# A change to a kernel

A Trainium2 kernel in raw Bass. Each change is traced through the code before it is run; then its result is given, and at the end why.

## The inputs

From the reference program:

~~~python
kernel_name = 'mk_flamingo_gated_d1_seqx_r4_f274e8'
~~~

The reference program's inputs, by name, type and shape:

~~~text
x: float32 [4, 512, 256]
ctx_1024: float32 [4, 512, 256]
g_xattn: float32 [1]
g_ffn: float32 [1]
L0_xattn_igate_kernel: float32 [768, 4]
L0_xattn_igate_bias: float32 [4]
L0_xattn_fgate_kernel: float32 [768, 4]
L0_xattn_fgate_bias: float32 [4]
L0_xattn_outnorm_scale: float32 [256]
L0_ffn_gate_w: float32 [9, 256]
L0_ffn_dyn_gate_w: float32 [8, 128, 256]
L0_ffn_dyn_up_w: float32 [8, 128, 256]
L0_ffn_dyn_down_w: float32 [8, 256, 128]
L0_ffn_sh_gate_w: float32 [1, 512, 256]
L0_ffn_sh_up_w: float32 [1, 512, 256]
L0_ffn_sh_down_w: float32 [1, 256, 512]
~~~

## The kernel

This version passes the check below. Parts that the changes do not touch are left out, as marked.

~~~python
import concourse.bass as bass
from concourse import mybir
from contextlib import ExitStack
def gated_mlstm_moe_block(nc, A, out):
    fp32, f32r, bf16, i32 = (mybir.dt.float32, mybir.dt.float32r, mybir.dt.bfloat16, mybir.dt.int32)
    ALU = mybir.AluOpType
    ACT = mybir.ActivationFunctionType
    AX = mybir.AxisListType
    P = 128
    B, SEQ, HD = 4, 512, 256
    NH, DH = 4, 64
    DA = DH + 1
    NC = SEQ // P
    NT = B * NC
    T = B * SEQ
    KH = HD // P
    E, EI = 8, 128
    SI = 512
    IC = SI // P
    CAP = 320
    EJ = 3
    EROWS = [128, 128, 64]
    NV = 5
    AHEAD = 14
    GAP = 2
    SHIFT = 4096.0
    DVE_HOT = (2, 2, 2, 3)
    HS = SEQ // 2
    NG = IC * 2
    HSTATS = (9, 17, 25, 30, 33)
    HNORM = (10, 18, 26, 31, 34)
    ADDX = (11, 19, 27, 32)
    STATS2 = (13, 21, 29, 35)
    NORM2 = (14, 22, 30, 36)
    X2T = (15, 23, 31, 37)
    ROUTE = (17, 25, 33, 38)
    CHOOSE = (18, 26, 34, 39)
    PICK = (19, 27, 35, 40)
    COUNT = (20, 28, 36, 41)
    CAPAC = (21, 29, 37, 42)
    ONEHOT = (22, 30, 38, 43)
    LISTS = (23, 31, 38, 45)
    GATEUP = (18, 26, 34, 42)
    DOWN = (24, 32, 40, 48)
    DSTEP = 2
    LAST = DOWN[B - 1] + DSTEP * NC + 1
    QSCALE = float(DH) ** -0.5
    NEG = -1.0e30
    ctx = ExitStack()
    with ctx:
        def sb(name, shape, dt=fp32):
            return ctx.enter_context(nc.sbuf_tensor(name, shape, dt))
        def sem(name):
            return ctx.enter_context(nc.semaphore(name))
        def bank(name):
            return ctx.enter_context(nc.psum_tensor(name, [P, 512], fp32))
        def order(h):
            return (h % 2) * 2 + h // 2
        def due(t, starts, count=1, every=1):
            return [(b, i) for b in range(B) for i in range(count) if starts[b] + i * every == t]
        def due_half(t, starts):
            return [(b, i) for b, i in due(t, starts, 2) if b < B - 1] + [(B - 1, 0)] * (starts[B - 1] == t)
        head_parts = [(b, 0, NC) for b in range(B - 1)] + [(B - 1, 0, NC // 2), (B - 1, NC // 2, NC)]
        def bc(ap, axis, n):
            ap = ap.unsqueeze(axis)
            shape = list(ap.shape)
            shape[axis] = n
            return ap.to_broadcast(shape)
        xs = sb("xs", [P, NT, HD])
        v_aug = sb("v_aug", [P, NT, NH, DA])
        kT = sb("kT", [P, KH, T])
        qT = sb("qT", [P, KH, T])
        x2T = sb("x2T", [P, KH, T])
        normed = sb("normed", [P, 2, NC, HD])
        wgu_sh = sb("wgu_sh", [P, 2, KH, SI])
        wd_sh = sb("wd_sh", [P, IC, HD])
        wgu_dyn = sb("wgu_dyn", [P, 2, E, KH, EI])
        wd_dyn = sb("wd_dyn", [P, E, HD])
        w_route = sb("w_route", [P, KH, E + 1])
        w_gates = sb("w_gates", [P, 3 * KH, 2 * NH])
        b_rows = sb("b_rows", [P, 2])
        w_rows = sb("w_rows", [P, 2 * KH, 2, 8, NH])
        g_pair = sb("g_pair", [P, 2])
        tanh_g = sb("tanh_g", [P, 2])
        half_gf = sb("half_gf", [P, 1])
        out_scale = sb("out_scale", [P, HD])
        ident = sb("ident", [P, P])
        ident_b = sb("ident_b", [P, P], bf16)
        tri_b = sb("tri_b", [P, P], bf16)
        ones_b = sb("ones_b", [P, P], bf16)
        causal_b = sb("causal_b", [P, NH, P], bf16)
        iota1 = sb("iota1", [P, P], bf16)
        tri_e = sb("tri_e", [P, E, E])
        row_of = sb("row_of", [P, NH, 32])
        head_of = sb("head_of", [P, NH])
        rep_of = sb("rep_of", [P, 8])
        is_a = sb("is_a", [P, 1])
        is_m = sb("is_m", [P, 1])
        is_hi = sb("is_hi", [P, 1])
        is_lo = sb("is_lo", [P, 1])
        hi_less_lo = sb("hi_less_lo", [P, 1])
        m_head = sb("m_head", [P, NH])
        a_head = sb("a_head", [P, NH])
        parity = sb("parity", [P, 2])
        par_sel = sb("par_sel", [P, P])
        pair_row = sb("pair_row", [P, B, 2])
        m_half = sb("m_half", [P, 16])
        act_sh = sb("act_sh", [P, 2, IC, SEQ])
        fmin, fabs, parts, u_row, w_row, n_row, av, av_lo = (act_sh[:, i // IC, i % IC, :] for i in range(2 * IC))
        fexp, av_hi = parts, fabs.bitcast(f32r)
        sig = sb("sig", [P, 2, SEQ])
        a_row, negm = sig[:, 0, :], sig[:, 1, :]
        m_row = sb("m_row", [P, SEQ])
        dec_row = sb("dec_row", [P, NC])
        dec_sel = sb("dec_sel", [P, B, 2, NC])
        dl = sb("dl", [P, SEQ], f32r)
        dr = sb("dr", [P, NC, NH, P], f32r)
# ... lines 118 to 161 left out
        before = sb("before", [P, NC, E])
# ... lines 163 to 207 left out
        def x2T_bank(b, k):
            return (s0_ps, s1_ps)[k] if b == B - 1 else t_ps
        def route_bank(b):
            return x2T_bank(b, 0)[:, 0:NC * (E + 1)].rearrange("p (c e) -> p c e", c=NC)
        near_ps = h_ps[:, 0:NH * DA].rearrange("p (h d) -> p h d", h=NH)
        csum_ps = t_ps[:, 64:64 + NC * E].rearrange("p (c e) -> p c e", c=NC)
        slots_ps = t_ps[:, 128:128 + E * EJ * NV]
        x2_dram = nc.dram_tensor("x2_rows", (T, HD), fp32, kind="Internal").ap()
# ... lines 216 to 233 left out
        gate_w_ready = sem("gate_w_ready")
        var1_ready, rstd1_ready = sem("var1_ready"), sem("rstd1_ready")
        scale1_ready, q_ready = sem("scale1_ready"), sem("q_ready")
        qT_psum, qT_act, qT_dve = sem("qT_psum"), sem("qT_act"), sem("qT_dve")
        gates_psum, gf_ready, gi_ready = sem("gates_psum"), sem("gf_ready"), sem("gi_ready")
        softplus_ready = sem("softplus_ready")
        mrow_ready, exps_ready = sem("mrow_ready"), sem("exps_ready")
        drows_ready = sem("drows_ready")
        decsel_ready = sem("decsel_ready")
        cols_psum, cols_ready = sem("cols_psum"), sem("cols_ready")
        d_psum, dexp_ready = sem("d_psum"), sem("dexp_ready")
        scores_psum = sem("scores_psum")
        c_ready, far_ready, near_psum = sem("c_ready"), sem("far_ready"), sem("near_psum")
        uv_ready, state_ready, heads_ready = sem("uv_ready"), sem("state_ready"), sem("heads_ready")
        hvar_ready, hrstd_ready, z_ready, x1_ready = (
            sem("hvar_ready"), sem("hrstd_ready"), sem("z_ready"), sem("x1_ready"))
        hscale_ready, scale2_ready = sem("hscale_ready"), sem("scale2_ready")
        var2_ready, rstd2_ready, x2_ready = sem("var2_ready"), sem("rstd2_ready"), sem("x2_ready")
        x2T_psum, x2T_ready = sem("x2T_psum"), sem("x2T_ready")
        route_psum, route_read = sem("route_psum"), sem("route_read")
        lsh_ready, ex_ready = sem("lsh_ready"), sem("ex_ready")
        valid_ready, csum_psum, csum_read = sem("valid_ready"), sem("csum_psum"), sem("csum_read")
        t9_ready, e9_ready = sem("t9_ready"), sem("e9_ready")
        pk_ready, val_ready = sem("pk_ready"), sem("val_ready")
        onehot_ready, onehot_pool, slots_psum, slots_read = sem("onehot_ready"), sem("onehot_pool"), sem("slots_psum"), sem("slots_read")
        gu_psum, sig_ready, act_ready = sem("gu_psum"), sem("sig_ready"), sem("act_ready")
        y_psum, o_ready = sem("y_psum"), sem("o_ready")
        x2_stored = [sem(f"x2_stored{b}") for b in range(B)]
        o_stored = [sem(f"o_stored{b}") for b in range(B)]
        slots_ready = sem("slots_ready")
        gathered = [sem(f"gathered{e}") for e in range(E)]
        xgT_psum, xgT_ready = sem("xgT_psum"), sem("xgT_ready")
        dg_psum, du_psum, dsig_ready, dact_ready = (
            sem("dg_psum"), sem("du_psum"), sem("dsig_ready"), sem("dact_ready"))
        dy_psum, ys_ready = sem("dy_psum"), sem("ys_ready")
        added = sem("added")
        block = ctx.enter_context(nc.Block())
        @block.sync
        def _(sp):
            for b in range(B):
                sp.dma_start(xs[:, b * NC:(b + 1) * NC, :], x_v[b]).then_inc(x_in[b], 16)
                sp.dma_start(kT[:, :, b * SEQ:(b + 1) * SEQ], kT_v[b]).then_inc(k_in[b], 16)
            for b in range(B):
                sp.dma_start(v_aug[:, b * NC:(b + 1) * NC, :, 0:DH].rearrange("p c h d -> p (c h) d"),
                             v_v[b]).then_inc(v_in, 16)
            sp.wait_ge(ones_ready, 2)
            sp.dma_start(out[T:T + P, :], state[:, 0, :, :].rearrange("p i d -> p (i d)")[:, 0:HD]).then_inc(
                spare_zero, 16)
            sp.dma_start(wgu_sh[:, :, :, :], A["wgu_sh"]).then_inc(w_sh_in, 16)
            sp.dma_start(wd_sh[:, :, :], A["wd_sh"]).then_inc(w_sh_in, 16)
            sp.dma_start(wgu_dyn[:, :, :, :, :], A["wgu_dyn"]).then_inc(w_dyn_in, 16)
            sp.dma_start(wd_dyn[:, :, :], A["wd_dyn"]).then_inc(w_dyn_in, 16)
            for t in range(LAST):
                for b, _ in due(t, NORM2):
                    sp.wait_ge(x2_ready, b + 1)
                    sp.dma_start(x2_v[b], normed[:, b % 2, :, :]).then_inc(x2_stored[b], 16)
                for b, _ in due(t - DSTEP * NC, DOWN):
                    sp.wait_ge(o_ready, NC * (b + 1))
                    sp.dma_start(out_v[b], xs[:, b * NC:(b + 1) * NC, :]).then_inc(o_stored[b], 16)
            for b in range(B):
                sp.wait_ge(x2_stored[b], 16)
                sp.wait_ge(o_stored[b], 16)
            sp.wait_ge(added, 16 * E * EJ)
        @block.gpsimd
        def _(pool):
            done = [0]
            def step(ins):
                done[0] += 1
                ins.then_inc(pool_step, 1)
                pool.wait_ge(pool_step, done[0])
            pool.memset(m_half[:, :], -0.5)
            pool.memset(ones_b[:, :], 1.0)
            pool.memset(tri_b[:, :], 1.0)
            pool.memset(causal_b[:, :, :], 0.0)
            pool.memset(tri_e[:, :, :], 1.0)
            pool.memset(row_of[:, :, :], 0.0)
            pool.memset(slots[:, :, :, :], 0.0)
            pool.memset(carry[:, :], 0.0)
            pool.memset(carry_b[:, :], 0.0)
            pool.memset(keep9[:, :, :], 1.0)
            step(pool.memset(ident[:, :], 0.0))
            pool.affine_select(out=ident[:, :], in_=ident[:, :], compare_op=ALU.not_equal, fill=1.0, base=0,
                               pattern=[[-1, P]], channel_multiplier=1)
            step(pool.affine_select(out=row_of[:, :, :], in_=row_of[:, :, :], compare_op=ALU.not_equal, fill=1.0,
                                    base=0, pattern=[[-1, NH], [-4, 32]], channel_multiplier=1))
            pool.tensor_copy(ident_b[:, :], ident[:, :])
            pool.affine_select(out=tri_b[:, :], in_=tri_b[:, :], compare_op=ALU.is_ge, fill=0.0, base=0,
                               pattern=[[1, P]], channel_multiplier=-1)
            pool.affine_select(out=causal_b[:, :, :], in_=causal_b[:, :, :], compare_op=ALU.is_ge, fill=NEG, base=0,
                               pattern=[[0, NH], [1, P]], channel_multiplier=-1)
            pool.affine_select(out=tri_e[:, :, :], in_=tri_e[:, :, :], compare_op=ALU.is_gt, fill=0.0, base=0,
                               pattern=[[1, E], [-1, E]], channel_multiplier=0)
            pool.iota(iota1[:, :], pattern=[[1, P]], base=1, channel_multiplier=0,
                      allow_small_or_imprecise_dtypes=True)
            pool.iota(spare_row[:, :], pattern=[[0, 1]], base=T - int(SHIFT), channel_multiplier=1,
                      allow_small_or_imprecise_dtypes=True)
            pool.iota(val[:, :, 0:1], pattern=[[0, NT * E], [0, 1]], base=-int(SHIFT), channel_multiplier=NT,
                      allow_small_or_imprecise_dtypes=True)
            pool.iota(val[:, :, 1:2].rearrange("p (n e) v -> p n (e v)", e=E), pattern=[[1, NT], [0, E]],
                      base=0, channel_multiplier=0,
                      allow_small_or_imprecise_dtypes=True).then_inc(consts_ready, 1)
            def rsqrt(m, src, dst, ready, count, signal):
                pool.wait_ge(ready, count)
                pool.tensor_tensor(dst[:, 0:m], src[:, 0:m], m_half[:, 0:m], ALU.pow).then_inc(signal, 1)
            def scaled_v(n):
                b, c = divmod(n, NC)
                if n >= 2:
                    pool.wait_ge(near_psum, n - 1)
                pool.tensor_tensor(uv[:, n % 2, :, :], v_aug[:, n, :, :], bc(u_t[:, c, b, :], 2, DA),
                                   ALU.mult).then_inc(uv_ready, 1)
            def add_x(b, i):
                c = slice(i * NC // 2, (i + 1) * NC // 2)
                pool.wait_ge(z_ready, 2 * b + i + 1)
                if b == 0 and i == 0:
                    pool.wait_ge(tanh_ready, 1)
                z = heads[:, b % 2, c, :, 0:DH]
                xb = xs[:, b * NC:(b + 1) * NC, :].rearrange("p c (h d) -> p c h d", h=NH)[:, c, :, :]
                step(pool.tensor_tensor(z, z, bc(out_scale[:, :].rearrange("p (h d) -> p h d", h=NH), 1, NC // 2),
                                        ALU.mult))
                pool.tensor_tensor(xb, z, xb, ALU.add).then_inc(x1_ready, 1)
            def one_hots(b, c):
                pool.wait_ge(pk_ready, b + 1)
                if b >= 1:
                    pool.wait_ge(slots_psum, b)
                for m in range(c * E, (c + 1) * E):
                    last = pool.tensor_scalar(onehot[:, m, :], iota1[:, :], pk[:, m:m + 1], None, ALU.is_equal)
                last.then_inc(onehot_pool, 1)
# ... lines 361 to 366 left out
            scaled_v(0)
            for t in range(LAST):
                if t % 2 == 1 and (t + 1) // 2 < NT:
                    scaled_v((t + 1) // 2)
                for p, (b, c0, c1) in enumerate(head_parts):
                    if HSTATS[p] == t:
                        g = slice(c0 * NH, c1 * NH)
                        rsqrt((c1 - c0) * NH, var_eps[:, g], rstd[:, g], hvar_ready, p + 1, hrstd_ready)
                for u in due_half(t, ADDX):
                    add_x(*u)
                for b, _ in due(t, STATS2):
                    rsqrt(NC, var2, rstd2, var2_ready, b + 1, rstd2_ready)
                for b, _ in due(t, CAPAC):
                    for c in range(DVE_HOT[b], NC):
                        one_hots(b, c)
            def gather(first, last):
                for i in range(first, min(last, E * EJ)):
                    e, j = divmod(i, EJ)
                    pool.indirect_dma_start(
                        out=rows[e][0:EROWS[j], j, :], out_offset=None, in_=x2_dram[:, :],
                        in_offset=bass.IndirectOffsetOnAxis(ap=slot_g[0:EROWS[j], i:i + 1], axis=0),
                        bounds_check=T - 1, oob_is_err=False).then_inc(gathered[e], 16)
            def scatter_add(e):
                if e == 0:
                    pool.wait_ge(slots_ready, 2)
                pool.wait_ge(ys_ready, e + 1)
                if e >= 1:
                    pool.wait_ge(added, 16 * EJ * e)
                for j in range(EJ):
                    pool.indirect_dma_start(
                        out=out[:, :], out_offset=bass.IndirectOffsetOnAxis(
                            ap=slot_s[0:EROWS[j], e * EJ + j:e * EJ + j + 1], axis=0),
                        in_=rows[e][0:EROWS[j], j, :], in_offset=None,
                        bounds_check=T + P - 1, oob_is_err=True, compute_op=ALU.add).then_inc(added, 16)
# ... lines 401 to 411 left out
        def _(act):
            done = [0]
            def step(ins):
                done[0] += 1
                ins.then_inc(act_step, 1)
                act.wait_ge(act_step, done[0])
# ... lines 418 to 447 left out
            for c in range(NC):
                s = slice(c * P, (c + 1) * P)
                if c >= 1:
                    act.activation(w_row[:, s], negm[:, s], ACT.Exp, bias=m_row[:, c * P - 1:c * P])
                last = act.activation(u_row[:, s], a_row[:, s], ACT.Exp, bias=negm[:, (c + 1) * P - 1:(c + 1) * P])
            last.then_inc(exps_ready, 1)
            act.wait_ge(parts_ready, 1)
            act.wait_ge(row_masks_ready, 1)
            act.activation(dl[:, :], parts[:, :], ACT.Identity, scale=is_a[:, :], bias=is_m[:, :])
            act.activation(dr[:, :, order(0), :], parts[:, :].rearrange("p (c s) -> p c s", c=NC), ACT.Identity,
                           scale=m_head[:, 0:1], bias=a_head[:, 0:1]).then_inc(dl_ready, 1)
            act.wait_ge(cols_psum, 1)
            for dst, src, c0 in ((u_t, s0_ps, 0), (w_t, d_ps, 1), (n_t, h_ps, 0)):
                act.copy(dst[:, c0:NC, :, :],
                         src[:, :].rearrange("p (c b r) -> p c b r", c=NC, b=B)[:, c0:NC, :, 0:NH])
            act.copy(dec_t[:, :, :, :].rearrange("p b a c -> p (b a c)"), y_ps[:, 0:B * 2 * NC]).then_inc(cols_ready, 1)
            act.wait_ge(small_in, 16 * 5)
            act.activation(tanh_g[:, :], g_pair[:, :], ACT.Tanh).then_inc(tanh_ready, 1)
            def decay(n):
                act.wait_ge(d_psum, n + 1)
                if n >= 2:
                    act.wait_ge(c_ready, n - 1)
                act.activation(dexp[:, n % 2, :], d_ps[:, :], ACT.Exp).then_inc(dexp_ready, 1)
            def norm_heads(b, i):
                hb = heads[:, b % 2, :, :, :].rearrange("p c h d -> p (c h) d")
                act.wait_ge(hscale_ready, b + 1)
                for g in range(i * NC * NH // 2, (i + 1) * NC * NH // 2):
                    last = act.activation(hb[:, g, 0:DH], hb[:, g, 0:DH], ACT.Identity, scale=hscale[:, g:g + 1],
                                          bias=hshift[:, g:g + 1])
                last.then_inc(z_ready, 1)
            def norm_rows(b):
                act.wait_ge(scale2_ready, b + 1)
                if b >= 2:
                    act.wait_ge(x2_stored[b - 2], 16)
                    act.wait_ge(x2T_psum, KH * (b - 1))
                for c in range(NC):
                    last = act.activation(normed[:, b % 2, c, :], xs[:, b * NC + c, :], ACT.Identity,
                                          scale=scale2[:, c:c + 1], bias=shift2[:, c:c + 1])
                last.then_inc(x2_ready, 1)
            def copy_x2T(b, k):
                act.wait_ge(x2T_psum, KH * b + k + 1)
                act.copy(x2T[:, k, b * SEQ:(b + 1) * SEQ], x2T_bank(b, k)[:, :]).then_inc(x2T_ready, 1)
            def copy_route(b):
                act.wait_ge(route_psum, b + 1)
                if b >= 2:
                    act.wait_ge(t9_ready, b - 1)
                act.copy(logit[:, b % 2, :, :], route_bank(b)).then_inc(route_read, 1)
            def gate_sigmoid(b, i):
                m = NG * b + i
                act.wait_ge(gu_psum, m + 1)
                if m >= 2:
                    act.wait_ge(act_ready, m - 1)
                act.activation(sig[:, m % 2, 0:HS], gu_ps[m % 2][:, 0:HS], ACT.Tanh, scale=0.5).then_inc(sig_ready, 1)
            for t in range(LAST):
                if t % 2 == 0 and t // 2 < NT:
                    decay(t // 2)
                for u in due(t - 1, GATEUP, NG):
                    gate_sigmoid(*u)
                for u in due_half(t, HNORM):
                    norm_heads(*u)
                for b, _ in due(t, NORM2):
                    if b < B - 1:
                        norm_rows(b)
                for u in due(t, X2T, KH):
                    copy_x2T(*u)
                for b, _ in due(t, ROUTE):
                    copy_route(b)
                for b, _ in due(t, CHOOSE):
                    act.wait_ge(lsh_ready, b + 1)
                    act.activation(ex[:, :, :], lsh[:, :, :], ACT.Exp).then_inc(ex_ready, 1)
                for b, _ in due(t, CAPAC):
                    act.wait_ge(t9_ready, b + 1)
                    act.activation(e9[:, :, :], t9[:, :, :], ACT.Exp).then_inc(e9_ready, 1)
            def copy_xgT(e):
                act.wait_ge(xgT_psum, e + 1)
                if e >= 2:
                    act.wait_ge(du_psum, e - 1)
                act.copy(xgT[:, e % 2, 0, :], s0_ps[:, 0:CAP])
                act.copy(xgT[:, e % 2, 1, :], d_ps[:, 0:CAP]).then_inc(xgT_ready, 1)
            def weigh(e):
                act.wait_ge(dy_psum, e + 1)
                for j in range(EJ):
                    src = y_ps[:, j * HD:(j + 1) * HD] if j < 2 else t_ps[0:EROWS[2], 0:HD]
                    last = act.activation(rows[e][0:EROWS[j], j, :], src, ACT.Copy,
                                          scale=slot_w[0:EROWS[j], e * EJ + j:e * EJ + j + 1])
                last.then_inc(ys_ready, 1)
            for e in range(E + 1):
                if e < E:
                    copy_xgT(e)
                    act.wait_ge(dg_psum, e + 1)
                    if e >= 2:
                        act.wait_ge(dact_ready, e - 1)
                    act.activation(sig[:, e % 2, 0:CAP], g_ps[:, 0:CAP], ACT.Tanh, scale=0.5).then_inc(dsig_ready, 1)
                if e >= 1:
                    weigh(e - 1)
        @block.tensor
        def _(pe):
            pe.wait_ge(consts_ready, 1)
            def gates_k(b):
                pe.wait_ge(k_in[b], 16)
                for m in range(KH):
                    pe.matmul(gate_ps[b][0:64, :], w_rows[:, KH + m, :, :, :].rearrange("p q j h -> p (q j h)"),
                              kT[:, m, b * SEQ:(b + 1) * SEQ], start=(m == 0), stop=False)
            def gates_q(b):
                pe.wait_ge(qT_act, b + 1)
                pe.wait_ge(qT_dve, b + 1)
                for m in range(KH):
                    last = pe.matmul(gate_ps[b][0:64, :], w_rows[:, m, :, :, :].rearrange("p q j h -> p (q j h)"),
                                     qT[:, m, b * SEQ:(b + 1) * SEQ], start=False, stop=(m == KH - 1))
                last.then_inc(gates_psum, 1)
            for b in range(B):
                pe.wait_ge(q_ready, b + 1)
                if b >= 2:
                    pe.wait_ge(qT_act, b - 1)
                    pe.wait_ge(qT_dve, b - 1)
                for k, dst in enumerate(qt_ps[b % 2]):
                    for c in range(NC):
                        last = pe.transpose(dst[:, c * P:(c + 1) * P], normed[:, b % 2, c, k * P:(k + 1) * P],
# ... lines 566 to 585 left out
            def scores(n):
                b, c = divmod(n, NC)
                tok = slice(n * P, (n + 1) * P)
                r = slice(32 * b, 32 * b + 32)
                if n >= 1:
                    pe.wait_ge(dexp_ready, n)
                pe.matmul(d_ps[:, :], dl[r, c * P:(c + 1) * P], dr[r, c, :, :].rearrange("p h s -> p (h s)"),
                          start=True, stop=False)
                pe.matmul(d_ps[:, :], ident_b[:, :], causal_b[:, :, :].rearrange("p h s -> p (h s)"),
                          start=False, stop=True).then_inc(d_psum, 1)
                if n >= 1:
                    pe.wait_ge(far_ready, n)
                for h in range(NH):
                    g = slice(DH * (h % 2), DH * (h % 2) + DH)
                    i = h // 2
                    last = pe.matmul(qk_ps[h % 2][:, i * P:(i + 1) * P], kT[g, i, tok], qT[g, i, tok],
                                     start=True, stop=True)
                if c > 0:
                    pe.wait_ge(state_ready, n)
                    for i in range(2):
                        last = pe.matmul(far_ps[i], qT[:, i, tok], state[:, (n - 1) % 2, i, :], start=True, stop=True)
                last.then_inc(scores_psum, 1)
            def near(n):
                if n >= 0:
                    pe.wait_ge(c_ready, n + 1)
                    pe.wait_ge(state_ready, n + 1)
                if n >= 1:
                    pe.wait_ge(heads_ready, n)
                for h in range(NH if n >= 0 else 0):
                    last = pe.matmul(near_ps[:, h, :], cmat[:, n % 2, order(h) * P:(order(h) + 1) * P],
                                     v_aug[:, n, h, :], start=True, stop=True)
                if n + 1 < NT:
                    pe.wait_ge(uv_ready, n + 2)
                    for h in range(NH):
                        g = slice(DH * (h % 2), DH * (h % 2) + DH)
                        last = pe.matmul(kv_ps[g, h // 2, :], v_aug[:, n + 1, h, 0:DH], uv[:, (n + 1) % 2, h, :],
                                         start=True, stop=True)
                last.then_inc(near_psum, 1)
            def transpose_x2(b, k):
                pe.wait_ge(x2_ready, b + 1)
                if b == B - 1:
                    pe.wait_ge(far_ready, NT)
                elif k >= 1:
                    pe.wait_ge(x2T_ready, KH * b + k)
                elif b >= 1:
                    pe.wait_ge(slots_read, b)
                for c in range(NC):
                    last = pe.transpose(x2T_bank(b, k)[:, c * P:(c + 1) * P], normed[:, b % 2, c, k * P:(k + 1) * P],
                                        ident[:, :])
                last.then_inc(x2T_psum, 1)
            def route(b):
                pe.wait_ge(x2T_ready, KH * (b + 1))
                for c in range(NC):
                    s = slice((b * NC + c) * P, (b * NC + c + 1) * P)
                    for k in range(KH):
                        last = pe.matmul(route_bank(b)[:, c, :], x2T[:, k, s], w_route[:, k, :],
                                         start=(k == 0), stop=(k == KH - 1))
                last.then_inc(route_psum, 1)
            def count(b):
                pe.wait_ge(valid_ready, b + 1)
                pe.wait_ge(route_read, b + 1)
                if b >= 1:
                    pe.wait_ge(slots_read, b)
                pe.matmul(csum_ps, ones_b[:, :], bc(carry_b[:, :], 1, NC), start=True, stop=False)
                for k in range(1, NC):
                    pe.matmul(csum_ps[:, k:NC, :], ones_b[:, :], valid_b[:, 0:NC - k, :], start=False, stop=False)
                pe.matmul(csum_ps, tri_b[:, :], valid_b[:, :, :], start=False, stop=True).then_inc(csum_psum, 1)
            def list_slots(b):
                pe.wait_ge(onehot_ready, sum(DVE_HOT[:b + 1]))
                pe.wait_ge(onehot_pool, NC * (b + 1) - sum(DVE_HOT[:b + 1]))
                pe.wait_ge(val_ready, EJ * (b + 1))
                pe.wait_ge(csum_read, b + 1)
                for e in range(E):
                    for c in range(NC):
                        m = c * E + e
                        last = pe.matmul(slots_ps[:, e * EJ * NV:(e + 1) * EJ * NV], onehot[:, m, :],
                                         val_j[:, m, :, :].rearrange("p j v -> p (j v)"),
                                         start=(c == 0), stop=(c == NC - 1))
                last.then_inc(slots_psum, 1)
            def gate_up(b, i):
                m = NG * b + i
                s = slice(b * SEQ + (i // IC) * HS, b * SEQ + (i // IC + 1) * HS)
                w_i = slice((i % IC) * P, (i % IC + 1) * P)
                pe.wait_ge(x2T_ready, KH * (b + 1))
                if m == 0:
                    pe.wait_ge(w_sh_in, 32)
                if m >= 2:
                    pe.wait_ge(act_ready, m - 1)
                for w in range(2):
                    for k in range(KH):
                        last = pe.matmul(gu_ps[m % 2][:, w * HS:(w + 1) * HS], wgu_sh[:, w, k, w_i],
                                         x2T[:, k, s], start=(k == 0), stop=(k == KH - 1))
                last.then_inc(gu_psum, 1)
            def down(b, c):
                pe.wait_ge(act_ready, NG * b + IC * (c // (NC // 2) + 1))
                if b * NC + c >= 1:
                    pe.wait_ge(o_ready, b * NC + c)
                for i in range(IC):
                    last = pe.matmul(y_ps[:, 0:HD], act_sh[:, b % 2, i, c * P:(c + 1) * P], wd_sh[:, i, :],
                                     start=(i == 0), stop=(i == IC - 1))
                last.then_inc(y_psum, 1)
            for t in range(LAST):
                n = t // 2
                if t % 2 == 0 and n < NT:
                    scores(n)
                if t % 2 == 1 and n <= NT:
                    near(n - 1)
                for u in due(t, GATEUP, NG):
                    gate_up(*u)
                for u in due(t, DOWN, NC, DSTEP):
                    down(*u)
                for b, _ in due(t, COUNT):
                    count(b)
                for b, _ in due(t, LISTS):
                    list_slots(b)
                for u in due(t, X2T, KH):
                    transpose_x2(*u)
                for b, _ in due(t, ROUTE):
                    route(b)
            def spread(e):
                pe.wait_ge(gathered[e], 16 * EJ)
                if e >= 1:
                    pe.wait_ge(xgT_ready, e)
                for k, dst in ((0, s0_ps), (1, d_ps)):
                    for t in range(EJ):
                        m = EROWS[t]
                        last = pe.transpose(dst[:, t * P:t * P + m], rows[e][0:m, t, k * P:(k + 1) * P],
                                            ident[0:m, 0:m])
                last.then_inc(xgT_psum, 1)
            def expert_gate_up(e):
                pe.wait_ge(xgT_ready, e + 1)
                if e >= 1:
                    pe.wait_ge(dact_ready, e)
                for w, dst, signal in ((0, g_ps, dg_psum), (1, u_ps, du_psum)):
                    for k in range(KH):
                        last = pe.matmul(dst[:, 0:CAP], wgu_dyn[:, w, e, k, :], xgT[:, e % 2, k, :],
                                         start=(k == 0), stop=(k == KH - 1))
                    last.then_inc(signal, 1)
            def expert_down(e):
                pe.wait_ge(dact_ready, e + 1)
                if e >= 1:
                    pe.wait_ge(ys_ready, e)
                for t in range(EJ):
                    m = EROWS[t]
                    dst = y_ps[:, t * HD:(t + 1) * HD] if t < 2 else t_ps[0:m, 0:HD]
                    last = pe.matmul(dst, act_d[:, e % 2, t * P:t * P + m], wd_dyn[:, e, :], start=True, stop=True)
                last.then_inc(dy_psum, 1)
            pe.wait_ge(w_dyn_in, 32)
            pe.wait_ge(o_ready, NT)
            pe.wait_ge(slots_read, B)
            spread(0)
            for e in range(E):
                expert_gate_up(e)
                if e + 1 < E:
                    spread(e + 1)
                expert_down(e)
        @block.vector
        def _(dve):
            done = [0]
            def step(ins):
                done[0] += 1
                ins.then_inc(dve_step, 1)
                dve.wait_ge(dve_step, done[0])
            def count(ins):
                done[0] += 1
                ins.then_inc(dve_step, 1)
                return done[0]
            stats_done = [0]
            def variance(m, width, eps, mean=mean):
                dve.tensor_tensor(st_s[:, 0:m], st[:, 0:m, 1], st[:, 0:m, 4], ALU.add)
                dve.tensor_tensor(st_v[:, 0:m], st[:, 0:m, 2], st[:, 0:m, 5], ALU.add)
                step(dve.tensor_tensor(st_d[:, 0:m], st[:, 0:m, 1], st[:, 0:m, 4], ALU.subtract))
                dve.tensor_scalar(mean[:, 0:m], st_s[:, 0:m], 0.5, None, ALU.mult)
                dve.tensor_scalar(st_v[:, 0:m], st_v[:, 0:m], 1.0 / width, eps, ALU.mult, ALU.add)
                step(dve.scalar_tensor_tensor(out=st_d2[:, 0:m], in0=st_d[:, 0:m], scalar=0.25, in1=st_d[:, 0:m],
                                              op0=ALU.mult, op1=ALU.mult))
# ... lines 762 to 765 left out
            def gate_weights():
                dve.wait_ge(small_in, 16 * 5)
                for m in range(KH):
                    for q in range(2):
                        wq, wk, wv = (bc(w_gates[:, m + KH * i, q * NH:(q + 1) * NH], 1, 8) for i in range(3))
                        dve.tensor_copy(w_rows[:, m, q, :, :], wq)
                        last = dve.tensor_tensor(w_rows[:, KH + m, q, :, :], wk, wv, ALU.add)
                last.then_inc(gate_w_ready, 1)
# ... lines 774 to 822 left out
            step(dve.scalar_tensor_tensor(out=a_row[:, :], in0=gi_row[:, :], scalar=b_rows[:, 0:1], in1=cs[:, :],
                                          op0=ALU.add, op1=ALU.subtract))
            step(dve.tensor_tensor_scan(m_row[:, :], ones_row[:, :], a_row[:, :], -3.0e38, ALU.mult, ALU.max))
            dve.tensor_tensor(dec_row[:, 1:NC], m_row[:, P - 1:(NC - 1) * P:P], m_row[:, 2 * P - 1:NC * P:P],
                              ALU.subtract)
# ... lines 828 to 849 left out
            def decay_scores(n):
                b, c = divmod(n, NC)
                dve.wait_ge(scores_psum, n + 1)
                dve.wait_ge(dexp_ready, n + 1)
# ... lines 854 to 868 left out
            def new_state(n):
                b, c = divmod(n, NC)
                dve.wait_ge(near_psum, n + 1)
                if n == 0:
                    dve.wait_ge(spare_zero, 16)
                if n >= 2:
                    dve.wait_ge(scores_psum, n)
                if c == 0 or c == NC - 1:
                    for a in range(2):
                        g, d = slice(DH * a, DH * a + DH), slice(DA * a, DA * a + DA)
                        last = dve.tensor_copy(state[g, n % 2, :, d], kv_ps[g, :, :])
                    last.then_inc(state_ready, 1)
                else:
                    dve.wait_ge(state_ready, n)
                    for i in range(2):
                        for a in range(2):
                            g, d = slice(DH * a, DH * a + DH), slice(DA * a, DA * a + DA)
                            last = dve.scalar_tensor_tensor(
                                out=state[g, n % 2, i, d], in0=state[g, (n - 1) % 2, i, d],
                                scalar=dec_t[g, b, i, c:c + 1], in1=kv_ps[g, i, :], op0=ALU.mult, op1=ALU.add)
                    last.then_inc(state_ready, 1)
            def join(n):
                b, c = divmod(n, NC)
                dve.wait_ge(near_psum, n + 2)
                dve.wait_ge(far_ready, n + 1)
                if b >= 2 and c == 0:
                    dve.wait_ge(x1_ready, 2 * (b - 1))
                dve.scalar_tensor_tensor(
                    out=heads[:, b % 2, c, :, :].rearrange("p h d -> p (h d)"),
                    in0=far[:, n % 2, :, :].rearrange("p h d -> p (h d)"), scalar=QSCALE,
                    in1=h_ps[:, 0:NH * DA], op0=ALU.mult, op1=ALU.add).then_inc(heads_ready, 1)
                dve.wait_ge(heads_ready, n + 1)
                for h in range(NH):
                    last = dve.bn_stats(st_h[:, c * NH + h, :], heads[:, b % 2, c, h, 0:DH])
                stats_done[0] = count(last)
            def head_stats(p, b, c0, c1):
# ... lines 905 to 907 left out
                a_sum = count(dve.scalar_tensor_tensor(out=den[:, g], in0=hb[:, :, DH], scalar=-1.0, in1=hb[:, :, DH],
                                                       op0=ALU.mult, op1=ALU.max))
                dve.wait_ge(dve_step, stats_done[0])
                sums = count(dve.tensor_tensor(st_s[:, g], st_h[:, g, 1], st_h[:, g, 4], ALU.add))
                dve.wait_ge(dve_step, a_sum)
                a_max = count(dve.tensor_tensor(den[:, g].rearrange(ch, h=NH), den[:, g].rearrange(ch, h=NH),
                                                n_t[:, c0:c1, b, :], ALU.max))
                difs = count(dve.tensor_tensor(st_d[:, g], st_h[:, g, 1], st_h[:, g, 4], ALU.subtract))
                m2 = count(dve.tensor_tensor(st_v[:, g], st_h[:, g, 2], st_h[:, g, 5], ALU.add))
# ... lines 917 to 931 left out
            def head_norm(p, b, c0, c1):
# ... lines 933 to 939 left out
                if p < B:
                    shift.then_inc(hscale_ready, 1)
                    return
                step(shift)
                hb = heads[:, b % 2, :, :, :].rearrange("p c h d -> p (c h) d")
# ... lines 945 to 953 left out
            def norm2_stats(b):
                dve.wait_ge(x1_ready, 2 * (b + 1))
                for c in range(NC):
                    last = dve.bn_stats(st[:, c, :], xs[:, b * NC + c, :])
                step(last)
                variance(NC, HD, 1e-5, mean2)
                dve.tensor_tensor(var2[:, :], st_v[:, 0:NC], st_d2[:, 0:NC], ALU.add).then_inc(var2_ready, 1)
            def norm2(b):
                dve.wait_ge(rstd2_ready, b + 1)
                if b == B - 1:
# ... lines 964 to 968 left out
                    last.then_inc(x2_ready, 1)
                    return
                if b >= 1:
                    dve.wait_ge(x2_ready, b)
# ... lines 973 to 975 left out
            def choose(b):
                lg = logit[:, b % 2, :, 0:E]
                pq = "p (c i) j -> p c i j"
                dve.wait_ge(route_read, b + 1)
                maxed = count(dve.tensor_reduce(lmax[:, :], lg, AX.X, ALU.max))
                absed = count(dve.scalar_tensor_tensor(out=labs[:, :, :], in0=lg, scalar=-1.0, in1=lg, op0=ALU.mult,
                                                       op1=ALU.max))
                li, lj = bc(lg, 3, E), bc(lg, 2, E)
                pd4, pm4 = (t[:, :, :].rearrange(pq, c=NC) for t in (pd, pm))
# ... lines 985 to 987 left out
                dve.wait_ge(dve_step, absed)
                amax = count(dve.tensor_tensor(pm4, bc(labs[:, :, :], 2, E), bc(labs[:, :, :], 3, E), ALU.max))
                flat = "p m j -> p (m j)"
                tri = bc(tri_e[:, :, :].rearrange("p i j -> p (i j)"), 1, NC)
# ... lines 992 to 1008 left out
            def pick(b):
# ... lines 1010 to 1024 left out
                dve.wait_ge(dve_step, dens)
                dens = count(dve.tensor_scalar(mden[:, :, :], mden[:, :, :], 1e-30, None, ALU.max))
                dve.wait_ge(dve_step, less)
                chosen = count(dve.scalar_tensor_tensor(out=valid[:, :, :].rearrange(ce),
# ... lines 1029 to 1047 left out
            def capacity(b):
# ... lines 1049 to 1071 left out
                dve.wait_ge(dve_step, masked)
                step(dve.tensor_reduce(lmax[:, :], l9[:, :, :], AX.X, ALU.max))
                dve.tensor_tensor(t9[:, :, :], l9[:, :, :], bc(lmax[:, :], 2, E + 1), ALU.subtract).then_inc(t9_ready, 1)
            def weights(b):
                kf = keep9[:, :, 0:E]
                dve.wait_ge(e9_ready, b + 1)
                step(dve.tensor_reduce(rsum[:, :], e9[:, :, :], AX.X, ALU.add))
                inverse = count(dve.reciprocal(rsum[:, :], rsum[:, :]))
                routed = count(dve.tensor_reduce(sdyn[:, :], e9[:, :, 0:E], AX.X, ALU.add))
                dve.wait_ge(dve_step, inverse)
                scale = count(dve.tensor_scalar(rsum[:, :], rsum[:, :], half_gf[:, :], None, ALU.mult))
                kept = count(dve.tensor_tensor(rw[:, :, :], rw[:, :, :], kf, ALU.mult))
                dve.wait_ge(dve_step, scale)
                step(dve.tensor_tensor(sdyn[:, :], sdyn[:, :], rsum[:, :], ALU.mult))
                step(dve.tensor_tensor(rw[:, :, :], rw[:, :, :], bc(sdyn[:, :], 2, E), ALU.mult))
                rf = rw[:, :, :].rearrange("p c e -> p (c e)")
                vb = val[:, b * NC * E:(b + 1) * NC * E, :]
                if b >= 1:
                    dve.wait_ge(slots_psum, b)
                step(dve.tensor_copy(vb[:, :, 2], rf))
                step(dve.tensor_tensor(res[:, :], rf, vb[:, :, 2], ALU.subtract))
                part = count(dve.tensor_copy(vb[:, :, 3], res[:, :]))
                dve.tensor_tensor(w_shared[:, b * NC:(b + 1) * NC], e9[:, :, E], rsum[:, :], ALU.mult)
                dve.wait_ge(dve_step, part)
                step(dve.tensor_tensor(res[:, :], res[:, :], vb[:, :, 3], ALU.subtract))
                step(dve.tensor_copy(vb[:, :, 4], res[:, :]))
                for j in range(EJ):
                    dve.scalar_tensor_tensor(out=val_j[:, :, j, :], in0=bc(tile_j[:, :], 2, NV), scalar=float(j),
                                             in1=vb, op0=ALU.is_equal,
                                             op1=ALU.mult).then_inc(val_ready, 1)
            def one_hots(b, c):
                m = slice(c * E, (c + 1) * E)
                dve.tensor_tensor(onehot[:, m, :], bc(iota1[:, :], 1, E), bc(pk[:, m], 2, P),
                                  ALU.is_equal).then_inc(onehot_ready, 1)
            def add_slots(b):
                dve.wait_ge(slots_psum, b + 1)
                sf = slots[:, :, :, :].rearrange("p e j v -> p (e j v)")
                dve.tensor_tensor(sf, sf, slots_ps, ALU.add).then_inc(slots_read, 1)
                dve.wait_ge(slots_read, b + 1)
            def silu_mul(b, i):
                m = NG * b + i
                dve.wait_ge(sig_ready, m + 1)
                if b >= 2 and i == 0:
                    dve.wait_ge(y_psum, NC * (b - 1))
                step(dve.scalar_tensor_tensor(out=sig[:, m % 2, 0:HS], in0=sig[:, m % 2, 0:HS], scalar=1.0,
                                              in1=gu_ps[m % 2][:, 0:HS], op0=ALU.add, op1=ALU.mult))
                dve.tensor_tensor(act_sh[:, b % 2, i % IC, (i // IC) * HS:(i // IC + 1) * HS], sig[:, m % 2, 0:HS],
                                  gu_ps[m % 2][:, HS:2 * HS], ALU.mult).then_inc(act_ready, 1)
            def shared_out(b, c):
                n = b * NC + c
                dve.wait_ge(y_psum, n + 1)
                dve.scalar_tensor_tensor(out=xs[:, n, :], in0=y_ps[:, 0:HD], scalar=w_shared[:, n:n + 1],
                                         in1=xs[:, n, :], op0=ALU.mult, op1=ALU.add).then_inc(o_ready, 1)
            for t in range(LAST):
                n = t // 2
                if t % 2 == 0 and n < NT:
                    decay_scores(n)
                if t % 2 == 1 and 1 <= n <= NT:
                    join(n - 1)
                if t % 2 == 1 and n < NT:
                    new_state(n)
                for u in due(t - 1, GATEUP, NG):
                    silu_mul(*u)
                for u in due(t - 1, DOWN, NC, DSTEP):
                    shared_out(*u)
                for p, part in enumerate(head_parts):
                    if HSTATS[p] == t:
                        head_stats(p, *part)
                for p, part in enumerate(head_parts):
                    if HNORM[p] == t:
                        head_norm(p, *part)
                for b, _ in due(t, STATS2):
                    norm2_stats(b)
                for b, _ in due(t, NORM2):
                    norm2(b)
                for b, _ in due(t, CHOOSE):
                    choose(b)
                for b, _ in due(t, PICK):
                    pick(b)
                for b, _ in due(t, CAPAC):
                    capacity(b)
                    weights(b)
                for b, _ in due(t, ONEHOT):
                    for c in range(DVE_HOT[b]):
                        one_hots(b, c)
                for b, _ in due(t, LISTS):
                    add_slots(b)
                if t == LISTS[B - 1]:
                    sl = slots[:, :, :, :].rearrange("p e j v -> p (e j) v")
                    dve.tensor_tensor(slot_w[:, :], sl[:, :, 3], sl[:, :, 4], ALU.add)
                    step(dve.tensor_tensor(slot_id[:, :], sl[:, :, 0], sl[:, :, 1], ALU.add))
                    step(dve.tensor_scalar(slot_id[:, :], slot_id[:, :], SHIFT, None, ALU.add))
                    dve.tensor_scalar(slot_g[:, :], slot_id[:, :], float(T - 1), None, ALU.min).then_inc(slots_ready, 1)
                    step(dve.tensor_scalar(spare[:, :], slot_id[:, :], SHIFT, spare_row[:, :], ALU.is_ge, ALU.mult))
                    dve.tensor_tensor(slot_w[:, :], slot_w[:, :], sl[:, :, 2], ALU.add)
                    dve.tensor_tensor(slot_s[:, :], slot_id[:, :], spare[:, :], ALU.add).then_inc(slots_ready, 1)
            for e in range(E):
                dve.wait_ge(dsig_ready, e + 1)
                step(dve.scalar_tensor_tensor(out=sig[:, e % 2, 0:CAP], in0=sig[:, e % 2, 0:CAP], scalar=1.0,
                                              in1=g_ps[:, 0:CAP], op0=ALU.add, op1=ALU.mult))
                dve.wait_ge(du_psum, e + 1)
                if e >= 2:
                    dve.wait_ge(dy_psum, e - 1)
                dve.tensor_tensor(act_d[:, e % 2, :], sig[:, e % 2, 0:CAP], u_ps[:, 0:CAP],
                                  ALU.mult).then_inc(dact_ready, 1)
def kernel(**inputs):
    import numpy as np
    import concourse.bacc as bacc
    from concourse.bass_utils import run_bass_kernel_spmd as run
    a = {k: np.asarray(v) for k, v in inputs.items()}
    P, KH = 128, 2
    def lay(t):
        return np.ascontiguousarray(t)
    x = a["x"].reshape(16, P, 256).transpose(1, 0, 2)
    ctx = a["ctx_1024"].reshape(16, P, 256).transpose(1, 0, 2)
    sh = np.stack([a["L0_ffn_sh_gate_w"][0], a["L0_ffn_sh_up_w"][0]])
    dyn = np.stack([a["L0_ffn_dyn_gate_w"], a["L0_ffn_dyn_up_w"]])
    gates = np.concatenate([a["L0_xattn_igate_kernel"], a["L0_xattn_fgate_kernel"]], axis=1)
    laid = {
        "x": lay(x),
# ... lines 1192 to 1199 left out
        "b_rows": lay(np.tile(np.stack([a["L0_xattn_igate_bias"], a["L0_xattn_fgate_bias"]], axis=1), (32, 1))),
# ... lines 1201 to 1205 left out
    aps = {k: nc.dram_tensor(f"in_{k}", v.shape, fp32, kind="ExternalInput").ap() for k, v in laid.items()}
    out = nc.dram_tensor("out_rows", (2048 + P, 256), fp32, kind="ExternalOutput").ap()
    gated_mlstm_moe_block(nc, aps, out)
    r = run(nc, [{f"in_{k}": v for k, v in laid.items()}], core_ids=[0])
    return r.results[0]["out_rows"][:2048].reshape(P, 16, 256).transpose(1, 0, 2).reshape(4, 512, 256)
~~~

## The check

Each version is built for the chip and then run in the instruction-level simulator with its race detector on. The run must end, and the outputs must be finite and agree with the reference within bounds. A version can fail by a data race, a semaphore race, a deadlock, NaN or inf, wrong values, a read of memory that it has not written, or a refusal by the build. The simulator fills memory that was never written with NaN and refuses most reads of bytes that still belong to an earlier tile. The race detector takes semaphore waits and drains, with what follows from them, as order. Queue order serves between TensorE's matmuls and transposes, except in the row-tile case below; on another engine it does not order a compute instruction's write after an earlier compute instruction's read, whatever the distance. It also counts as data races, when nothing orders them, two engines on one PSUM bank and 32-partition quadrant, reads included; two matmuls from different row tiles of one tiling mode into one bank and quadrant; and two Pool instructions in which different Q7 cores both read or both write the same 16 partitions, the cores being counted from each operand's start partition. A wait on an engine's compute instruction covers its earlier compute instructions. Most reads of SBUF or PSUM bytes last written under another tensor's name are refused, padding included.

## Change 1, to the kernel above

~~~diff
--- before.py
+++ after.py
@@ -40,10 +40,15 @@
     CAPAC = (21, 29, 37, 42)
     ONEHOT = (22, 30, 38, 43)
     LISTS = (23, 31, 38, 45)
-    GATEUP = (18, 26, 34, 42)
-    DOWN = (24, 32, 40, 48)
-    DSTEP = 2
-    LAST = DOWN[B - 1] + DSTEP * NC + 1
+    GATEUP = (18, 26, 34, 40)
+    GRATE = (1, 1, 1, 2)
+    DOWN = (24, 32, 40, 44)
+    DSTEP = (2, 2, 2, 1)
+    gate_up_at = [GATEUP[b] + i // GRATE[b] for b in range(B) for i in range(NG)]
+    act_at = gate_up_at[1:] + [gate_up_at[-1] + 1]
+    down_at = [DOWN[b] + c * DSTEP[b] for b in range(B) for c in range(NC)]
+    store_at = [down_at[NC * b + NC - 1] + 2 for b in range(B)]
+    LAST = max(down_at[-1], act_at[-1]) + 3
     QSCALE = float(DH) ** -0.5
     NEG = -1.0e30
     ctx = ExitStack()
@@ -58,6 +63,8 @@
             return (h % 2) * 2 + h // 2
         def due(t, starts, count=1, every=1):
             return [(b, i) for b in range(B) for i in range(count) if starts[b] + i * every == t]
+        def at(t, times, count):
+            return [divmod(u, count) for u, when in enumerate(times) if when == t]
         def due_half(t, starts):
             return [(b, i) for b, i in due(t, starts, 2) if b < B - 1] + [(B - 1, 0)] * (starts[B - 1] == t)
         head_parts = [(b, 0, NC) for b in range(B - 1)] + [(B - 1, 0, NC // 2), (B - 1, NC // 2, NC)]
@@ -287,7 +294,7 @@
                 for b, _ in due(t, NORM2):
                     sp.wait_ge(x2_ready, b + 1)
                     sp.dma_start(x2_v[b], normed[:, b % 2, :, :]).then_inc(x2_stored[b], 16)
-                for b, _ in due(t - DSTEP * NC, DOWN):
+                for b, _ in due(t, store_at):
                     sp.wait_ge(o_ready, NC * (b + 1))
                     sp.dma_start(out_v[b], xs[:, b * NC:(b + 1) * NC, :]).then_inc(o_stored[b], 16)
             for b in range(B):
@@ -501,7 +508,7 @@
             for t in range(LAST):
                 if t % 2 == 0 and t // 2 < NT:
                     decay(t // 2)
-                for u in due(t - 1, GATEUP, NG):
+                for u in at(t, act_at, NG):
                     gate_sigmoid(*u)
                 for u in due_half(t, HNORM):
                     norm_heads(*u)
@@ -690,9 +697,9 @@
                     scores(n)
                 if t % 2 == 1 and n <= NT:
                     near(n - 1)
-                for u in due(t, GATEUP, NG):
+                for u in at(t, gate_up_at, NG):
                     gate_up(*u)
-                for u in due(t, DOWN, NC, DSTEP):
+                for u in at(t, down_at, NC):
                     down(*u)
                 for b, _ in due(t, COUNT):
                     count(b)
@@ -1130,9 +1137,9 @@
                     join(n - 1)
                 if t % 2 == 1 and n < NT:
                     new_state(n)
-                for u in due(t - 1, GATEUP, NG):
+                for u in at(t, act_at, NG):
                     silu_mul(*u)
-                for u in due(t - 1, DOWN, NC, DSTEP):
+                for u in at(t - 1, down_at, NC):
                     shared_out(*u)
                 for p, part in enumerate(head_parts):
                     if HSTATS[p] == t:
~~~

### Trace

1. The diff, hunk by hunk.
   - Constants: `GATEUP[3]` goes from 42 to 40, `DOWN[3]` from 48 to 44, and `DSTEP` becomes a tuple. `GRATE`, `gate_up_at`, `act_at`, `down_at`, `store_at` and a new `LAST` appear.
   - Helper `at(t, times, count)`: returns `(b, i)` pairs for the flat unit numbers due at t, in ascending unit order.
   - sync: output stores of `xs` follow `store_at`, waiting on `o_ready`.
   - scalar: `gate_sigmoid` follows `act_at` (reads `gu_ps`, writes `sig`; semaphores `gu_psum`, `act_ready`, `sig_ready`).
   - tensor: `gate_up` follows `gate_up_at` (`gu_ps`, `x2T`) and `down` follows `down_at` (`y_ps`, `act_sh`; semaphores `y_psum`, `o_ready`).
   - vector: `silu_mul` follows `act_at` (`sig`, `act_sh`, `act_ready`) and `shared_out` follows `down_at` plus one.

2. The tables, by hand, with `NG = 8`.
   - `gate_up_at`: b=0 gives 18..25, b=1 gives 26..33, b=2 (rate 1) gives 34..41. b=3 (rate 2) gives 40,40,41,41,42,42,43,43.
   - By flat number: unit 21 at 39, 22 at 40, 23 at 41, 24 at 40, 25 at 40, 26 at 41, 27 at 41, 28 and 29 at 42, 30 and 31 at 43.
   - The table is not monotone at the border between batches 2 and 3.
   - `act_at` is the same list shifted by one: unit 20 at 39, 21 at 40, 22 at 41, 23 at 40, 24 at 40, 25 at 41, 26 at 41, 27 and 28 at 42, 29 and 30 at 43, 31 at 44.

3. `down_at`: 24,26,28,30; 32,34,36,38; 40,42,44,46; 44,45,46,47. It also overlaps: unit 10 at 44, 11 at 46, 12 at 44, 13 at 45, 14 at 46, 15 at 47. `store_at` is 32, 40, 48, 49. `LAST = max(47, 44) + 3 = 50`, so `range(LAST)` reaches 49 and the last store is issued. Does the larger range drop or double any routing step? The last entries of the other tables are at most 45, so each is still met once.

4. Do the first batches change? Unit 0: `gate_up_at[0]` = 18 and `act_at[0]` = 19, as before. Unit 7: gate_up at 25, act at `gate_up_at[8]` = 26, the same as 18 + 7 + 1. Unit 15: act at 34, the same as 26 + 7 + 1. For batch 0 the store falls at 32, equal to the old 24 + 2*4. Up to t = 39 the emission orders are those of the old tables. That part closes with equal numbers.

5. Issue order on the tensor queue at t = 40. `scores` and `near` are past, since n = 20 exceeds NT = 16. `at(40, gate_up_at, 8)` scans units upward and yields 22, 24, 25, that is (2,6), (3,0), (3,1). Unit 23 comes only at t = 41, after unit 25. The waits use the flat number as though units ran in order: `m = NG * b + i` and `pe.wait_ge(act_ready, m - 1)`.
   - Unit 22 waits for `act_ready >= 21`. After its increment `gu_psum` reaches 23, from units 0..22.
   - Unit 24 waits for `act_ready >= 23`. Until it passes, `gu_psum` stays at 23, because unit 24 would make the 24th increment.

6. Who can bring `act_ready` to 23? The increment is in `silu_mul`, emitted on vector by `act_at`. Through t = 39 units 0..20 have run, giving 21. At t = 40 the order is 21, 23, 24.
   - Unit 21 waits for `sig_ready >= 22` and gives `act_ready` = 22.
   - Unit 23 is next and would give 23. It waits for `sig_ready >= 24`.

7. Who can bring `sig_ready` to 24? Scalar emits `gate_sigmoid` in the same order: 0..20, then 21, 23, 24. Unit 21 waits for `gu_psum >= 22` and `act_ready >= 20`, both reachable, and brings `sig_ready` to 22. Unit 23 then runs `act.wait_ge(gu_psum, 24)`, while `gu_psum` is 23. Even if it passed, `sig_ready` would be only 23, not the 24 that `silu_mul` of unit 23 demands; the next sigmoid in the queue, unit 24, waits for `gu_psum >= 25`.

8. Could any other instruction supply the missing increment? `gu_psum` is raised only by `gate_up`, `act_ready` only by `silu_mul`, and `sig_ready` only by `gate_sigmoid`; the expert phase uses `dg_psum`, `dsig_ready` and `dact_ready`. Unit 23 of `gate_up`, whose own `act_ready` wait is only for 22, could run, but it sits behind unit 24 on the same queue, and the Trainium skill says MATMULs start and complete in program order. The cycle is therefore: tensor at unit 24 needs `act_ready` 23; vector at unit 23 needs `sig_ready` 24; scalar at unit 23 needs `gu_psum` 24; that increment belongs to tensor unit 24.

9. Could the earlier steps stall or race before this? Unit 22 needs `act_ready` 21, met by units 0..20. `x2T_ready >= 24/3 = 8` for batch 3 comes from `copy_x2T` at t = 37, before t = 40 on scalar. `down(2,0)` at t = 40 is issued after the blocked unit, so it never starts. No reordered access to `gu_ps`, `sig` or `act_sh` takes place before the stop, so a bank or buffer race from the swapped order of units 23 and 24 is not reached.

10. The down table, briefly. At t = 44 tensor issues units 10 and 12. Unit 12 waits for `o_ready >= 12`, while vector at t = 45 emits `shared_out` 10, then 12. Units 0..10 give 11, and `shared_out` 12 waits for `y_psum >= 13` with only 11 produced. This is a second closed circle, met later. The build side is plain: no new tensor, shape or operand is added, and the lists are ordinary Python integers.

11. Weighing. The circle at t = 40 depends on counts alone, so every schedule meets it. The second circle at t = 44 lies behind it, and the possible overwrites lie behind both. The forecast is that three engines stop waiting on each other with `gu_psum` at 23, `act_ready` at 22 and `sig_ready` at 22, and the run does not end.

Verdict before the run: it deadlocks (chance of passing: 2 in 100).

### Result

The version deadlocked.

~~~text
DeadlockException: Deadlock detected!
simulate(): machine quiescent with 23 timeline(s) still parked — deadlock:
  Core 0: DVE waits for ACT, ACT waits for PE, PE waits for DVE.
  Core 0: DVE is stuck at I-3156 (TensorScalarPtr, kernel.py:1123): sig_ready (Sem177) is 22 and must be >= 24. ACT I-756 (Activation, kernel.py:507) would add 1, but comes 1 instruction after I-755, where ACT is stuck; 9 more instructions would add to it.
  Core 0: ACT is stuck at I-755 (EventSemaphore, just before kernel.py:507): gu_psum (Sem176) is 23 and must be >= 24. PE I-1717 (Matmult, kernel.py:683) would add 1, but comes 3 instructions after I-1714, where PE is stuck; 8 more instructions would add to it.
  Core 0: PE is stuck at I-1714 (Matmult, kernel.py:683): act_ready (Sem178) is 22 and must be >= 23. DVE I-3158 (TensorTensor, kernel.py:1125) would add 1, but comes 1 instruction after I-3156, where DVE is 
~~~

## Trying a fix

Steps 5 to 8 found this fault: `act_ready` 22 of 23 on PE, `sig_ready` 22 of 24 on DVE, `gu_psum` 23 of 24 on ACT. Both tables need ascending units: `GATEUP[3]` returns to 42, while `DSTEP[2]` becomes 1, removing step 10's overlap and keeping `DOWN[3]` at 44.

~~~diff
--- before.py
+++ after.py
@@ -41,8 +41,8 @@
     ONEHOT = (22, 30, 38, 43)
     LISTS = (23, 31, 38, 45)
-    GATEUP = (18, 26, 34, 40)
+    GATEUP = (18, 26, 34, 42)
     GRATE = (1, 1, 1, 2)
     DOWN = (24, 32, 40, 44)
-    DSTEP = (2, 2, 2, 1)
+    DSTEP = (2, 2, 1, 1)
     gate_up_at = [GATEUP[b] + i // GRATE[b] for b in range(B) for i in range(NG)]
     act_at = gate_up_at[1:] + [gate_up_at[-1] + 1]
~~~

Units 24 to 31 now come at 42 to 45, and `down_at` ends 40 to 47, so flat counts match issue order. The closest waits are `down(2, 2)` at 42 and `down(3, 2)` at 46: each needs a `silu_mul` of its own tick, which vector emits before `capacity` at 42 and after `add_slots` at 45. Neither closes a circle. `LAST` stays 50. Left-out aliases remain a small risk. Chance of passing: 92 in 100.

The patched version passed the check.

The run confirms that both tables in ascending order end the ring; the patched version was not run on a chip. The patch cures the fault and keeps `LAST` at 50, giving up the start of batch 3's `gate_up` at 40. "The closest waits" omits `down(3, 0)` at 44, which needs unit 27 of its own tick. It also omits the `act_ready` waits of `gate_up` units 25, 27, 29 and 31, and the `o_ready` waits of `down` units 9 to 15: each is met by a `silu_mul` or a `shared_out` of the waiting unit's own tick. `DOWN[3] = 47` could replace the `DSTEP` hunk; no run tested that, or either hunk alone.

## Why change 1 failed

The deciding rule comes from the code: each threshold is computed from the flat unit number, so every queue must take the units in ascending order. The old tables did: in `gate_up`, batch 2 ended at 41 and batch 3 began at 42; in `down`, the border lay between 46 and 48. A chip would hang too: the Trainium skill's "Debugging Trainium Hangs" names an unsatisfiable set of semaphore waits as a cause.

The trace in hindsight. The forecast was right, by the real cause. Steps 5 to 7 decided it. Step 9 has two slips. One is the derivation "`x2T_ready >= 24/3 = 8`": the code waits for `KH * (b + 1)`, which is 2 * 4 = 8, so the value stands and the route to it does not. The other is the time: `due(t, X2T, KH)` puts `copy_x2T(3, 0)` at t = 37 and `copy_x2T(3, 1)` at t = 38, so the eighth increment is emitted at t = 38, still before t = 40. Step 3 speaks of "the larger range", but `LAST` falls from 48 + 2 * 4 + 1 = 57 to 50; its conclusion stands, since the last entry of the other tables is 45. Step 11 puts the possible overwrites behind both circles; those that step 9 names, from units 23 and 24 at t = 40 and 41, lie behind the first only, and are not reached. The second circle in step 10 follows from the printed lines but was not run, since the stop came first. The patched version lacks it, because its units 10, 11 and 12 fall at 42, 43 and 44. Step 8's claims that only one function raises each semaphore also cover left-out lines; the message agrees for two of them, since it lists 1 + 9 further instructions for `sig_ready` (22 of 32) and 1 + 8 for `gu_psum` (23 of 32).

To carry over. When a schedule table gives each batch its own start and rate, and the waits count flat unit numbers, list every unit's time across batch borders and check that each engine takes the units in ascending order.
